# A change to a kernel

A Trainium2 kernel in Tile for eight cores. Each change is traced through the code before it is run; then its result is given, and at the end why.

## The inputs

From the reference program:

~~~python
kernel_name = 'mk_seq_postln_d1_jaxref_r4_0c6e3d'
_drawn_inputs = setup_float32
def setup_float32(seed: int=0):
    np.random.seed(seed)
    _w = jnp.asarray
    def _L0_attn_setup():
        import jax, jax.numpy as jnp
        import numpy as np
        import math
        DIM = 256
        HEADS = 16
        HEAD_DIM = DIM // HEADS
        B, N = (1, 1024)
        key = jax.random.key(0)
        k1, k2, k3, k4 = jax.random.split(key, 4)
        content = jax.random.normal(k1, (B, N, DIM), dtype=jnp.float32)
        Wq = jnp.eye(DIM, dtype=jnp.float32) + 0.02 * jax.random.normal(k2, (DIM, DIM), dtype=jnp.float32)
        Wk = jnp.eye(DIM, dtype=jnp.float32) + 0.02 * jax.random.normal(k3, (DIM, DIM), dtype=jnp.float32)
        Wv = jnp.eye(DIM, dtype=jnp.float32) + 0.02 * jax.random.normal(k4, (DIM, DIM), dtype=jnp.float32)
        return {'content': content, 'Wq': Wq, 'Wk': Wk, 'Wv': Wv}
    _L0_attn_in = _L0_attn_setup()
    def _L0_ffn_setup():
        import jax, jax.numpy as jnp
        import numpy as np
        import math
        DMODEL = 256
        DFF = 1024
        NUM_EXPERTS = 8
        TOPK = 2
        CAP_FACTOR = 1.25
        EPS = 1.1920929e-07
        def _trunc_normal(key, shape, fan_in, scale=1.0):
            std = scale * (1.0 / fan_in) ** 0.5
            return jax.random.truncated_normal(key, -2.0, 2.0, shape, jnp.float32) * std
        key = jax.random.key(0)
        ks = jax.random.split(key, 5)
        return {'x': jax.random.normal(ks[0], (2, 512, DMODEL), jnp.float32), 'router_weight': _trunc_normal(ks[1], (NUM_EXPERTS, DMODEL), DMODEL), 'ff_pre_act_weight': _trunc_normal(ks[2], (NUM_EXPERTS, DFF, DMODEL), DMODEL), 'gate_weight': _trunc_normal(ks[3], (NUM_EXPERTS, DFF, DMODEL), DMODEL), 'ff_post_act_weight': _trunc_normal(ks[4], (NUM_EXPERTS, DMODEL, DFF), DFF)}
    _L0_ffn_in = _L0_ffn_setup()
    _d = {'L0_attn_content': _L0_attn_in['content'], 'L0_attn_Wq': _L0_attn_in['Wq'], 'L0_attn_Wk': _L0_attn_in['Wk'], 'L0_attn_Wv': _L0_attn_in['Wv'], 'L0_ffn_router_weight': _L0_ffn_in['router_weight'], 'L0_ffn_ff_pre_act_weight': _L0_ffn_in['ff_pre_act_weight'], 'L0_ffn_gate_weight': _L0_ffn_in['gate_weight'], 'L0_ffn_ff_post_act_weight': _L0_ffn_in['ff_post_act_weight']}
    _x0 = _d['L0_attn_content']
    _d['L0_attn_content'] = jax.random.normal(jax.random.fold_in(jax.random.key(0), 1), (2, 2048, 256), dtype=_x0.dtype)
    del _x0
    return _d
def setup_float32(seed=0):
    import zlib
    import numpy as np
    out = dict(_drawn_inputs(seed))
    spreads = {}
    factors = {}
    for name, (base, spread) in spreads.items():
        noise = np.random.default_rng([zlib.crc32(name.encode()), seed]).standard_normal(out[name].shape)
        drawn = base * np.exp(spread * noise) if base else spread * noise
        out[name] = jnp.asarray(drawn.astype(out[name].dtype))
    for name, factor in factors.items():
        out[name] = (out[name] * factor).astype(out[name].dtype)
    return out
def setup_inputs():
    return {k: jnp.asarray(v).astype(jnp.bfloat16) for k, v in setup_float32(0).items()}
~~~

## The kernel

This version passes the check below. Parts that the changes do not touch are left out, as marked.

~~~python
import ml_dtypes
import numpy as np
import concourse.bass as bass
import concourse.tile as tile
from concourse import mybir
AF = mybir.ActivationFunctionType
ALU = mybir.AluOpType
AX = mybir.AxisListType
F32 = mybir.dt.float32
BF16 = mybir.dt.bfloat16
I32 = mybir.dt.int32
U32 = mybir.dt.uint32
N = 2048
D = 256
NH = 16
HD = 16
E = 8
DFF = 1024
NQ = 512
# ... lines 20 to 25 stand in the diff
def input_shard_spec():
    e = (("core_a", "core_b", "hbm"), None, None)
    return {
        "L0_attn_content": ("core_a", None, None),
# ... lines 30 to 32 left out
    }
def _consts():
    cb = np.zeros((128, 128 * 3 + W), np.float32)
    cb[:, 0:128] = np.eye(128)
# ... lines 37 to 43 stand in the diff
        cf[32 * h + 16, 136] = 1.0
# ... lines 45 to 63 stand in the diff
        sb = st.enter_context(tc.sbuf_pool(name="sb", bufs=1))
        early_st = ExitStack()
# ... lines 66 to 71 stand in the diff
            return pM.tile([128, 512], F32, name=name, tag="m")
        def psum_b(name):
            return pM.tile([128, 1024], BF16, name=name, tag="m")
        ET = mybir.EngineType
# ... lines 76 to 82 stand in the diff
        wn = {k: cst.tile([128, 2, D], BF16, name="wn" + k) for k in "qkv"}
        def load_x(eng, a):
            eng.dma_start(out=xn[:, 4 * a:4 * a + 4, :],
                          in_=content[0, 512 * a:512 * a + 512, :].rearrange("(t p) d -> p t d", p=128))
# ... lines 87 to 89 left out
        pid = nc.sync.partition_id()
        xq_src = content[0].rearrange("(t p c) d -> c p t d", c=4, p=128)
# ... lines 92 to 98 left out
        nc.gpsimd.dma_start(out=cf[:], in_=cf_d[:])
        load_x(nc.sync, 2)
        load_x(nc.sync, 3)
        rw = cst.tile([8, D], BF16, name="rw")
        nc.gpsimd.dma_start(out=rw[:], in_=ins["L0_ffn_router_weight"][:, :])
        idb = cb[:, 0:128]
        utri = cb[:, 128:256]
        ones = cb[:, 256:384]
        iota1 = cb[:, 384:384 + W]
# ... lines 108 to 114 stand in the diff
        warm = cst.tile([128, 1], F32, name="warm")
        nc.vector.memset(warm[:], 0.0)
        nc.scalar.activation(warm[:], warm[:], AF.Exp)
        def pad_w(k):
            nc.vector.tensor_copy(wp[k][:, :, :, :, 0:HD], wn[k][:].rearrange("p t (g h e) -> p t g h e", g=4, h=4))
        vaug = sb.tile([128, 16, NH, HD + 1], BF16, name="vaug")
        nc.gpsimd.memset(vaug[:, :, :, HD:HD + 1], 1.0)
        v0 = cst.tile([128, 32], BF16, name="v0")
        nc.gpsimd.memset(v0[:], 0.0)
        nc.gpsimd.memset(v0[:, HD:HD + 1], 1.0)
        zz = cst.tile([128, 512], BF16, name="zz")
# ... lines 126 to 141 stand in the diff
                nc.tensor.matmul(ps[:, 0:n], lhsT=wp["q"][:, k, g].rearrange("p h e -> p (h e)"), rhs=xqT[:, k, c0:c0 + n],
                                 start=(k == 0), stop=(k == 1))
            for a in range(2):
                if a and act:
                    nc.scalar.activation(QT[a][g][:, c0:c0 + n], ps[:, 0:n], AF.Identity, scale=cf[:, 178 + a:179 + a])
# ... lines 147 to 152 stand in the diff
            for k in range(2):
                nc.tensor.matmul(ps[:], lhsT=wp["k"][:, k, g].rearrange("p h e -> p (h e)"), rhs=xT[:, k, sl],
                                 start=(k == 0), stop=(k == 1))
            if act:
# ... lines 157 to 162 stand in the diff
                kt = 2 * kp + t
                for k in range(2):
                    nc.tensor.matmul(ps[:, D * t:D * t + D], lhsT=xT[:, k, 128 * kt:128 * kt + 128],
                                     rhs=wn["v"][:, k, :], start=(k == 0), stop=(k == 1))
            nc.vector.tensor_copy(vaug[:, 2 * kp:2 * kp + 2, :, 0:HD],
                                  ps[:].rearrange("p (t h e) -> p t h e", t=2, h=NH))
        mine = early.tile([128, 6144], BF16, name="mine")
        every = sb.tile([128, 8, 6144], BF16, name="every")
# ... lines 171 to 180 left out
        def weight_steps(pre, gate, post):
            for m, t in enumerate((pre, gate)):
                for k in range(2):
                    ps = psum_b("w_ps")
# ... lines 185 to 188 left out
            for a2 in range(2):
                ps = psum_b("w_ps")
# ... lines 191 to 196 left out
            with tc.collective(replica_groups=GROUPS, shared_outs=[every[:]], sems=1) as cc:
                (recv,) = cc.sems
                inc = cc.remote_dma_broadcast_einops(every[:], mine[:], remote_sem=recv, repeat="R p f -> S p R f")
                cc.wait_inc(recv, inc, acquire=[every[:]])
            yield 1
        w_pre = every[:, :, 0:2048].rearrange("p e (k f) -> p e k f", k=2)
        w_gate = every[:, :, 2048:4096].rearrange("p e (k f) -> p e k f", k=2)
        w_post = every[:, :, 4096:6144].rearrange("p e (k f) -> p e k f", k=8)
        rwf = cst.tile([8, D], F32, name="rwf")
        rwT = cst.tile([128, 2, 8], BF16, name="rwT")
# ... lines 207 to 227 left out
            def ensure(self, key):
                while key not in self.done:
                    assert self.step() is not None, key
            def run(self, budget):
                self.hook += 1
                if budget:
                    due = [f for h, f in self.later if h <= self.hook]
                    self.later = [(h, f) for h, f in self.later if h > self.hook]
                    for f in due:
                        budget -= f() or 0
                if self.idle:
                    self.idle -= 1
                    return
                if not budget and not self.light:
                    return
                self.credit = min(self.credit + budget, budget + 300)
                if self.light:
                    self.credit = max(self.credit, 1)
                while self.credit > 0:
                    c = self.step()
                    if c is None:
                        self.credit = 0
                        return
                    self.light = c < 0
                    if c < 0:
                        self.idle = -c - 1
                        self.credit = 0
                        return
                    self.credit -= c
# ... lines 257 to 260 left out
        bg = Background()
        NCHK = len(CHUNKS)
        C0 = [sum(CHUNKS[:j]) for j in range(NCHK)]
        Z = [sb.tile([128, CHUNKS[j] // 128, D], F32, name=f"z{j}") for j in range(NCHK)]
# ... lines 265 to 267 left out
        def emit_qk(j, g, u, a):
            ch = CHUNKS[j]
            s_ = pS.tile([128, 2, 2, ch], F32, name="s", tag="s")
            for b in range(2):
                kt = 2 * u + b
                for i in range(2):
                    r = 64 * i
                    nc.tensor.matmul(s_[:, i, b, :], lhsT=KT[g][r:r + 64, 128 * kt:128 * kt + 128],
# ... lines 276 to 284 stand in the diff
            for b in range(2):
                lo = 32 * (2 * u + b) - C0[j]
                if 0 <= lo < CHUNKS[j]:
                    pm = sb.tile([128, 2, 32], BF16, name="pm", tag="pm", bufs=8)
                    nc.vector.tensor_tensor(out=pm[:], in0=p[:, :, b, lo:lo + 32],
                                            in1=mk[:].unsqueeze(1).broadcast_to([128, 2, 32]), op=ALU.mult)
                    pms[b] = pm
            return pms
        def emit_pv(j, g, u, a, p, first):
            ch = CHUNKS[j]
            y = y_acc
            lo = [32 * (2 * u + b) - C0[j] for b in range(2)]
# ... lines 297 to 310 left out
        def emit_mixed(j, g, u, a, pms):
            y = y_acc
            for b in pms:
                lo = 32 * (2 * u + b) - C0[j]
# ... lines 315 to 319 left out
        def emit_quad_end(j, g):
# ... lines 321 to 324 left out
            def rest():
                pt = psum("yt_ps")
                ptv = pt[:, 0:nt * 256].rearrange("p (t a x) -> p t a x", t=nt, a=2)
                for t in range(nt):
                    for a in range(2):
                        nc.tensor.transpose(ptv[:, t, a, :], ys[:, a, 128 * t:128 * t + 128], idf)
                yt = sb.tile([128, nt, 4, HD + 1], F32, name="yt", tag="yt", bufs=2)
                pair = ptv.rearrange("p t a (i b e) -> p t a i b e", i=2, b=2)
                even = sb.tile([128, nt, 4, HD + 1], F32, name="yte", tag="yte", bufs=2)
# ... lines 334 to 348 stand in the diff
            return rest
        def layernorm(z, nt, outs_, j, tail=False):
            mv = mp.tile([128, nt, 2], F32, name="mv", tag=f"mv{j}", bufs=2)
            stt = mp.tile([128, nt, 6], F32, name="stt", tag=f"stt{j}", bufs=2)
            for t in range(nt):
                nc.vector.bn_stats(out=stt[:, t, :], in_=z[:, t, :])
            for t in range(nt):
                nc.vector.bn_aggr(out=mv[:, t, :], in_=stt[:, t, :])
            yield -1
            v = mp.tile([128, nt], F32, name="lnv", tag=f"lnv{j}", bufs=2)
            nc.vector.tensor_scalar(out=v[:], in0=mv[:, :, 1], scalar1=EPS_LN, scalar2=None, op0=ALU.add)
            sh = mp.tile([128, nt], I32, name="lnsh", tag=f"lnsh{j}", bufs=2)
            nc.vector.tensor_scalar(out=sh[:], in0=v[:].bitcast(I32), scalar1=1, scalar2=None, op0=ALU.logical_shift_right)
            y = mp.tile([128, nt], F32, name="lny", tag=f"lny{j}", bufs=2)
            nc.vector.tensor_scalar(out=y[:].bitcast(I32), in0=sh[:], scalar1=-1.0, scalar2=float(0x5F1FFFF9),
                                    op0=ALU.mult, op1=ALU.add)
            for it, (c1, c2) in enumerate(((-0.703952253, 1.68191391), (-0.5, 1.5))):
                a = mp.tile([128, nt], F32, name="lna", tag=f"lna{j}", bufs=2)
                nc.vector.tensor_tensor(out=a[:], in0=y[:], in1=y[:], op=ALU.mult)
                b = mp.tile([128, nt], F32, name="lnb", tag=f"lnb{j}", bufs=2)
                nc.vector.scalar_tensor_tensor(out=b[:], in0=a[:], scalar=c1, in1=v[:], op0=ALU.mult, op1=ALU.mult)
                y2 = mp.tile([128, nt], F32, name="lny", tag=f"lny{j}", bufs=2)
                nc.vector.scalar_tensor_tensor(out=y2[:], in0=b[:], scalar=c2, in1=y[:], op0=ALU.add, op1=ALU.mult)
                y = y2
                if it == 0:
                    yield -1
            if tail:
                nb = mp.tile([128, nt], F32, name="lnn", tag=f"lnn{j}", bufs=2)
                nc.vector.scalar_tensor_tensor(out=nb[:], in0=mv[:, :, 0], scalar=-1.0, in1=y[:], op0=ALU.mult, op1=ALU.mult)
            for o in outs_:
                for t in range(nt):
                    if tail and t % 2:
                        nc.scalar.activation(o[:, t, :], z[:, t, :], AF.Identity, bias=nb[:, t:t + 1], scale=y[:, t:t + 1])
                    else:
# ... lines 383 to 388 stand in the diff
            ch, nt = CHUNKS[j], CHUNKS[j] // 128
            Wc = SLOTS[ch]
            gx = 512 // Wc // 4 * 4
            def bank(name):
                return tailp["p"].tile([128, 512], F32, name=name, tag="t") if "p" in tailp and name in ("g_ps", "p_ps", "gp_ps") else psum(name)
            def bank_b(name):
                return psum_b(name)
            def evac(o, i, act=True):
                if "p" in tailp and act:
# ... lines 398 to 400 left out
            def T(shape, dt, name, bufs=1):
                tag = {"z2": "x1T", "GW": "G", "x1l": "ob"}.get(name, name)
                shared = tag in ("GWT", "eo", "h", "th", "u", "ob", "x1T")
                return mp.tile(shape, dt, name=f"{name}_{j}", tag=f"{tag}{ch if shared else 'j%d' % j}", bufs=bufs)
# ... lines 405 to 418 left out
            ps = bank_b("x1t_ps")
# ... lines 420 to 426 left out
            lp = bank("lg_ps")
# ... lines 428 to 442 left out
            ixf = T([128, nt, 2], F32, "ixf")
            nc.vector.tensor_copy(ixf[:], idx[:, :, 0:2])
            oh = T([128, nt, 2, 8], F32, "oh")
            nc.vector.tensor_tensor(out=oh[:], in0=iota8.unsqueeze(1).unsqueeze(1).broadcast_to([128, nt, 2, 8]),
                                    in1=ixf[:].unsqueeze(3).broadcast_to([128, nt, 2, 8]), op=ALU.is_equal)
            msk = T([128, nt, 8], BF16, "msk")
            nc.vector.tensor_tensor(out=msk[:], in0=oh[:, :, 0, :], in1=oh[:, :, 1, :], op=ALU.add)
            yield -2
            ex = T([128, nt, 8], F32, "ex")
            nc.scalar.activation(ex[:], df[:], AF.Exp)
            pp = bank("pos_ps")
# ... lines 454 to 457 left out
            wt = T([128, nt, 8], F32, "wt")
            def weights():
                sm = T([128, nt, 1], F32, "sm")
                nc.vector.tensor_reduce(out=sm[:], in_=ex[:], op=ALU.add, axis=AX.X)
                nc.vector.reciprocal(sm[:], sm[:])
                pr = T([128, nt, 2], F32, "pr")
                nc.vector.tensor_tensor(out=pr[:], in0=ex[:, :, 0:2], in1=sm[:].broadcast_to([128, nt, 2]), op=ALU.mult)
                kw = pr
                for r in range(2):
                    dn = T([128, nt, 1], F32, f"dn{r}")
                    nc.vector.tensor_tensor(out=dn[:], in0=kw[:, :, 0:1], in1=kw[:, :, 1:2], op=ALU.add)
                    nc.vector.tensor_scalar(out=dn[:], in0=dn[:], scalar1=EPS, scalar2=None, op0=ALU.max)
                    k2 = T([128, nt, 2], F32, f"kw{r}")
                    nc.vector.reciprocal(dn[:], dn[:])
                    nc.vector.tensor_tensor(out=k2[:], in0=kw[:], in1=dn[:].broadcast_to([128, nt, 2]), op=ALU.mult)
                    kw = k2
                    yield
                wt2 = T([128, nt, 2, 8], F32, "wt2")
                nc.vector.tensor_tensor(out=wt2[:], in0=oh[:], in1=kw[:].unsqueeze(3).broadcast_to([128, nt, 2, 8]), op=ALU.mult)
# ... lines 477 to 482 stand in the diff
                nc.vector.tensor_tensor(out=G[:, :, e0:e0 + 4],
                                        in0=iota1[:, 0:Wc].unsqueeze(1).unsqueeze(1).broadcast_to([128, nt, 4, Wc]),
                                        in1=posb[:, :, e0:e0 + 4].broadcast_to([128, nt, 4, Wc]), op=ALU.is_equal)
                if e0 == 0:
                    yield -1
            pos = T([128, nt, 8], F32, "pos")
            nc.vector.tensor_copy(pos[:], posb[:, :, :, 0])
# ... lines 490 to 501 left out
            for e0 in range(0, 8, gx):
                for k in range(2):
                    ps = bank("xe_ps")
# ... lines 505 to 516 left out
            def gw_t(t):
                ps = bank_b("gw_ps")
                for e in range(8):
                    nc.tensor.transpose(ps[0:Wc, 128 * e:128 * e + 128], GW[:, t, e, :], idb)
                evac(GWT[:, t].rearrange("p e c -> p (e c)"), ps[0:Wc, :])
                return 1024
            side = []
            for t in range(nt):
                for e0 in (0, 4):
                    side.append(lambda t=t, e0=e0: gw_build(t, e0))
                    if A == 2:
                        side += [lambda: 1] * 3
            if A > 2:
# ... lines 530 to 535 stand in the diff
            def finish_round(e, a0, gp, pp):
                if a0 == 0:
                    hs[e] = T([128, 8, Wc], BF16, "h", bufs=2)
                h = hs[e]
                th = T([128, A * Wc], BF16, "th", bufs=2)
                if A > 2:
                    nc.scalar.activation(th[:], gp, AF.Silu)
                    nc.vector.tensor_tensor(out=h[:, a0:a0 + A, :].rearrange("p a w -> p (a w)"), in0=th[:], in1=pp,
# ... lines 544 to 568 left out
            for e in range(8):
                for a0 in range(0, 8, A):
                    if A == 2:
                        ps = bank("gp_ps")
                        gp, pp = ps[:, 0:2 * Wc], ps[:, 256:256 + 2 * Wc]
                    else:
                        gp, pp = bank("g_ps")[:, 0:A * Wc], bank("p_ps")[:, 0:A * Wc]
# ... lines 576 to 605 left out
            yield nt * 2 * D
            state[j] = "combined"
            z2 = T([128, nt, D], F32, "z2")
            for t in range(nt):
                nc.vector.tensor_tensor(out=z2[:, t, :], in0=cp[:, t, :], in1=x1[:, t, :], op=ALU.add)
            yield -1
            ob = T([128, nt, D], BF16, "ob")
# ... lines 613 to 619 stand in the diff
                for t in range(nt):
                    cc.wait_inc(cc.sems[t], inc, acquire=[rc[:, t]])
            for t in range(nt):
# ... lines 623 to 629 stand in the diff
                nc.tensor.matmul(wps[:], lhsT=zz[:, 0:128], rhs=zz[:], start=True, stop=True)
            pad_w("k")
            xpose(xn, xT, 0)
            pad_w("q")
            xpose(xq, xqT, 0, 2)
# ... lines 635 to 641 stand in the diff
                if what[0] == "x":
                    xpose(xn, xT, 4 * i)
                elif what[0] == "v":
                    proj_v(i)
# ... lines 646 to 651 stand in the diff
            xpose(xq, xqT, 2, 2)
            yield 512
            wts = load_w()
            for g in range(1, 4):
                proj_q(g)
                yield 1024
                for a in range(4):
# ... lines 659 to 667 stand in the diff
                bg.done.add(("v", i))
                yield 1024
            router_w()
            yield 64
        def open_mp():
            nonlocal mp
            if mp is None:
# ... lines 675 to 681 stand in the diff
        man.__enter__()
        mp = None
        bg.gens.append(prologue())
        units = []
# ... lines 686 to 692 left out
        ptile, masks = {}, {}
# ... lines 694 to 716 left out
        def quad_end():
# ... lines 718 to 720 left out
            rest = emit_quad_end(j, g)
# ... lines 722 to 725 left out
            if g == 3:
                def start_moe():
                    open_mp()
                    bg.gens.append(moe(j, 2))
                bg.later.append((bg.hook + 3, start_moe))
        for n in range(L + 2):
            s_ = None
            if n < L:
# ... lines 734 to 739 stand in the diff
                do_pv((n - 3, n - 2))
            if n < 10:
                bg.run(1000)
            elif n < 64:
                bg.run(640)
# ... lines 745 to 751 stand in the diff
        ps_st.close()
        tailp["p"] = st.enter_context(tc.psum_pool(name="pT", bufs=4, reuse_waits="tile"))
        last = moe(NCHK - 1, 4)
        for quota in (0, 0, 5, 2, 1, 1, 1) + (2,) * 99:
# ... lines 756 to 758 left out
            while quota > 0 and state.get(NCHK - 2) != "combined":
                c = bg.step()
                if c is None:
                    break
                quota -= 1
        while state.get(NCHK - 2) != "combined":
            bg.step()
# ... lines 766 to 768 stand in the diff
~~~

## The check

Each version is built for the chip and then run in the instruction-level simulator with its race detector on. The run must end, and the outputs must be finite and agree with the reference within bounds. A version can fail by a data race, a semaphore race, a deadlock, NaN or inf, wrong values, a read of memory that it has not written, or a refusal by the build. The simulator fills memory that was never written with NaN and refuses most reads of bytes that still belong to an earlier tile. Tile gives a tile its slot at its first write; tiles of one tag take their slots in the order in which the code first writes them, while other ready work may be reordered; a deadlock over slots is found when the kernel is built. The race detector takes semaphore waits and drains, with what follows from them, as order. Queue order serves between TensorE's matmuls and transposes, except in the row-tile case below; on another engine it does not order a compute instruction's write after an earlier compute instruction's read, whatever the distance. It also counts as data races, when nothing orders them, two engines on one PSUM bank and 32-partition quadrant, reads included; two matmuls from different row tiles of one tiling mode into one bank and quadrant; and two Pool instructions in which different Q7 cores both read or both write the same 16 partitions, the cores being counted from each operand's start partition. A wait on an engine's compute instruction covers its earlier compute instructions. Most reads of SBUF or PSUM bytes last written under another tensor's name are refused, padding included.

## Change 1, to the kernel above

~~~diff
--- before.py
+++ after.py
@@ -20,6 +20,11 @@
 CHUNKS = (256, 256)
 SLOTS = {256: 104, 128: 64}
 W = 104
+CF = 204
+SHIFT = 50.0
+LIM = 120.0
+REC_MAX = 1e30
+CAP = 1280.0
 EPS_LN = 1e-5
 EPS = 1.1920929e-07
 GROUPS = [list(range(8))]
@@ -37,7 +42,7 @@
     cb[:, 128:256] = np.triu(np.ones((128, 128)), 1)
     cb[:, 256:384] = 1.0
     cb[:, 384:384 + W] = np.arange(1, W + 1)[None]
-    cf = np.zeros((128, 144 + 36), np.float32)
+    cf = np.zeros((128, CF), np.float32)
     cf[:, 0:128] = np.eye(128)
     cf[:, 128:136] = np.arange(8)[None]
     for h in range(4):
@@ -45,19 +50,28 @@
         for i in range(17):
             cf[32 * h + i, 144 + 17 * (h // 2) + i] = 1.0
         cf[32 * h:32 * h + 32, 178 + h % 2] = 1.0
+        cf[32 * h:32 * h + 32, 180 + h] = 1.0
+    cf[:, 184] = -SHIFT
+    cf[:, 185:197] = -1.0
     k = np.arange(128)[:, None]
     i = np.arange(32)[None]
     mk = np.stack([(k <= 4 * i + c) for c in range(4)]).astype(np.float32)
     b = ml_dtypes.bfloat16
-    return cb.astype(b), cf, mk.astype(b)
+    cq = np.zeros((8, 128, 8), np.float32)
+    for c in range(8):
+        for t in range(4):
+            cq[c, :, t] = 4 * (128 * t + np.arange(128)) + c % 4
+            cq[c, :, 4 + t] = cq[c, :, t] + 2048 * (c // 4)
+    return cb.astype(b), cf, mk.astype(b), cq
 def kernel(tc, ins, outs):
     nc = tc.nc
     out = outs[0]
     content = ins["L0_attn_content"]
-    cbn, cfn, mkn = _consts()
+    cbn, cfn, mkn, cqn = _consts()
     cb_d = nc.inline_tensor(cbn, name="const_b")
     cf_d = nc.inline_tensor(cfn, name="const_f")
     mk_d = nc.inline_tensor(mkn, name="const_m")
+    cq_d = nc.inline_tensor(cqn, name="const_q")
     from contextlib import ExitStack
     with ExitStack() as st:
         cst = st.enter_context(tc.sbuf_pool(name="cst", bufs=1))
@@ -66,6 +80,7 @@
         early = early_st.enter_context(tc.sbuf_pool(name="early", bufs=1))
         pY = st.enter_context(tc.psum_pool(name="pY", bufs=1))
         pM = st.enter_context(tc.psum_pool(name="pM", bufs=3))
+        mp_st = ExitStack()
         ps_st = ExitStack()
         pS = ps_st.enter_context(tc.psum_pool(name="pS", bufs=2))
         def psum(name):
@@ -76,7 +91,7 @@
         man0 = tc.manual_schedule(engines={ET.PE, ET.Activation, ET.DVE, ET.Pool, ET.SP})
         man0.__enter__()
         cb = cst.tile([128, 384 + W], BF16, name="cb")
-        cf = cst.tile([128, 180], F32, name="cf")
+        cf = cst.tile([128, CF], F32, name="cf")
         mk = cst.tile([128, 32], BF16, name="mk")
         xn = early.tile([128, 16, D], BF16, name="xn")
         xq = sb.tile([128, 4, D], BF16, name="xq")
@@ -108,7 +123,15 @@
         idf = cf[:, 0:128]
         iota8 = cf[:, 128:136]
         kbias = cf[:, 136:137]
-        sel = cf[:, 144:178]
+        hsel = cf[:, 180:184]
+        shift = cf[:, 184:185]
+        limit = cf[0:1, 185:197]
+        sc = cst.tile([128, 12], F32, name="sc")
+        nc.vector.memset(sc[:], 0.25)
+        kmx = cst.tile([128, 4], F32, name="kmx")
+        kq = cst.tile([128, 4], F32, name="kq")
+        qmx = cst.tile([128, 8], F32, name="qmx")
+        recs = cst.tile([128, 64], F32, name="recs")
         wp = {k: cst.tile([128, 2, 4, 4, 32], BF16, name="wp" + k) for k in "kq"}
         for k in "kq":
             nc.vector.memset(wp[k][:], 0.0)
@@ -126,16 +149,32 @@
         nc.vector.memset(zz[:], 0.0)
         xT = early.tile([128, 2, N], BF16, name="xT")
         xqT = early.tile([128, 2, NQ], BF16, name="xqT")
-        def xpose(src, dst, t0, nt=4):
+        def xpose(src, dst, t0, nt=4, mid=lambda: None):
             ps = psum_b("xt_ps")
             pv = ps[:, 0:256 * nt].rearrange("p (k t c) -> p k t c", k=2, t=nt)
             for t in range(nt):
                 for k in range(2):
                     nc.tensor.transpose(pv[:, k, t, :], src[:, t0 + t, 128 * k:128 * k + 128], idb)
+            mid()
             nc.vector.tensor_copy(dst[:, :, 128 * t0:128 * t0 + 128 * nt],
                                   ps[:, 0:256 * nt].rearrange("p (k n) -> p k n", k=2))
         KT = [sb.tile([128, N], BF16, name=f"KT{g}") for g in range(4)]
         QT = [[sb.tile([128, NQ], BF16, name=f"QT{a}{g}") for g in range(4)] for a in range(2)]
+        def absmax(o, i):
+            nc.vector.tensor_reduce(out=o, in_=i, op=ALU.max, axis=AX.X, apply_absolute_value=True)
+        def bound(col, n, km, qm):
+            prod = sb.tile([128, 2, 4], BF16, name="bprod", tag="bprod", bufs=2)
+            nc.vector.scalar_tensor_tensor(out=prod[:, 0:n, :], in0=hsel.unsqueeze(1).broadcast_to([128, n, 4]), scalar=km,
+                                           in1=qm.unsqueeze(2).broadcast_to([128, n, 4]), op0=ALU.mult, op1=ALU.mult)
+            def rest():
+                ps = psum("b_ps")
+                nc.tensor.matmul(ps[:, 0:4 * n], lhsT=ones, rhs=prod[:, 0:n, :].rearrange("p n h -> p (n h)"),
+                                 start=True, stop=True)
+                mx = sb.tile([128, 2], F32, name="bmx", tag="bmx", bufs=2)
+                nc.vector.tensor_reduce(out=mx[:, 0:n], in_=ps[:, 0:4 * n].rearrange("p (n h) -> p n h", h=4), op=ALU.max, axis=AX.X)
+                nc.vector.tensor_scalar(out=sc[:, col:col + n], in0=mx[:, 0:n], scalar1=4 * LIM, scalar2=0.25,
+                                        op0=ALU.is_le, op1=ALU.mult)
+            return rest
         def proj_q(g, c0=0, n=NQ, act=False):
             ps = psum("q_ps")
             for k in range(2):
@@ -147,6 +186,8 @@
                 else:
                     nc.vector.tensor_scalar(out=QT[a][g][:, c0:c0 + n], in0=ps[:, 0:n], scalar1=cf[:, 178 + a:179 + a],
                                             scalar2=None, op0=ALU.mult)
+            j0 = c0 // 256
+            absmax(qmx[:, 2 * g + j0:2 * g + j0 + n // 256], ps[:, 0:n].rearrange("p (j c) -> p j c", c=256))
         def proj_k(g, a, act=False):
             ps = psum("k_ps")
             sl = slice(512 * a, 512 * a + 512)
@@ -157,6 +198,16 @@
                 nc.scalar.activation(KT[g][:, sl], ps[:], AF.Identity, bias=kbias)
             else:
                 nc.vector.tensor_scalar(out=KT[g][:, sl], in0=ps[:], scalar1=kbias, scalar2=None, op0=ALU.add)
+            if g == 0:
+                absmax(kmx[:, a:a + 1], ps[:])
+        def kmax(g):
+            if g == 0:
+                absmax(kq[:, 0:1], kmx[:])
+                return
+            f1 = sb.tile([128, 1024], BF16, name="kf", tag="kf")
+            nc.gpsimd.tensor_tensor(out=f1[:], in0=KT[g][:, 0:1024], in1=KT[g][:, 1024:2048], op=ALU.abs_max)
+            nc.gpsimd.tensor_tensor(out=f1[:, 0:512], in0=f1[:, 0:512], in1=f1[:, 512:1024], op=ALU.abs_max)
+            absmax(kq[:, g:g + 1], f1[:, 0:512])
         def proj_v(kp):
             ps = psum("v_ps")
             for t in range(2):
@@ -276,9 +327,10 @@
                                      rhs=QT[a][g][r:r + 64, C0[j]:C0[j] + ch], start=True, stop=True,
                                      skip_group_check=True)
             return s_
-        def emit_exp(j, s_):
+        def emit_exp(j, g, u, s_):
             p = sb.tile([128, 2, 2, CHUNKS[j]], BF16, name="p", tag="p", bufs=5)
-            nc.scalar.activation(p[:], s_[:], AF.Exp, scale=0.25)
+            col = u // 2 if j == 0 and g == 0 else 4 + 2 * g + j
+            nc.scalar.activation(p[:], s_[:], AF.Exp, scale=sc[:, col:col + 1], bias=shift)
             return p
         def emit_mask(j, u, p):
             pms = {}
@@ -334,15 +386,16 @@
                 ytv = yt[:].rearrange("p t (i a) e -> p t i a e", i=2)
                 evv = even[:].rearrange("p t (i a) e -> p t i a e", i=2)
                 for a in range(2):
-                    nc.vector.tensor_copy(evv[:, :, :, a, :], pair[:, :, a, :, 0, 0:HD + 1])
+                    nc.vector.tensor_scalar(out=evv[:, :, :, a, :], in0=pair[:, :, a, :, 0, 0:HD + 1], scalar1=1e-36,
+                                            scalar2=None, op0=ALU.add)
                 for a in range(2):
                     nc.vector.tensor_tensor(out=ytv[:, :, :, a, :], in0=pair[:, :, a, :, 1, 0:HD + 1], in1=evv[:, :, :, a, :],
                                             op=ALU.add)
-                rec = sb.tile([128, nt, 4, 1], F32, name="rec", tag="rec", bufs=2)
-                nc.vector.reciprocal(rec[:], yt[:, :, :, HD:HD + 1])
+                rec = recs[:, 32 * j + 8 * g:32 * j + 8 * g + 8].rearrange("p (t h o) -> p t h o", t=nt, o=1)
+                nc.vector.reciprocal(rec, yt[:, :, :, HD:HD + 1])
                 zs = Z[j][:, :, 64 * g:64 * g + 64]
                 nc.vector.tensor_tensor(out=zs.rearrange("p t (h e) -> p t h e", h=4), in0=yt[:, :, :, 0:HD],
-                                        in1=rec[:].broadcast_to([128, nt, 4, HD]), op=ALU.mult)
+                                        in1=rec.broadcast_to([128, nt, 4, HD]), op=ALU.mult)
                 t0 = C0[j] // 128
                 nc.vector.tensor_tensor(out=zs, in0=zs, in1=xq[:, t0:t0 + nt, 64 * g:64 * g + 64], op=ALU.add)
                 return 1000
@@ -383,6 +436,36 @@
                         nc.vector.tensor_scalar(out=o[:, t, :], in0=z[:, t, :], scalar1=mv[:, t, 0:1], scalar2=y[:, t:t + 1],
                                                 op0=ALU.subtract, op1=ALU.mult)
         tailp = {}
+        routed = {}
+        def flag_send():
+            pay = mp.tile([128, 12], BF16, name="pay")
+            cnt = mp.tile([128, 2, 8], F32, name="cnt")
+            top = mp.tile([128, 4], F32, name="top")
+            for j, (msk, posb) in routed.items():
+                nc.vector.tensor_reduce(out=cnt[:, j, :], in_=msk[:].rearrange("p t e -> p e t"), op=ALU.add, axis=AX.X)
+                nc.vector.tensor_reduce(out=top[:, j:j + 1], in_=posb[:].rearrange("p t e o -> p (t e o)"), op=ALU.max, axis=AX.X)
+            nc.vector.tensor_reduce(out=top[:, 2:3], in_=recs[:], op=ALU.max, axis=AX.X)
+            nc.vector.tensor_reduce(out=top[:, 3:4], in_=sc[:], op=ALU.min, axis=AX.X)
+            nc.vector.tensor_tensor(out=pay[:, 0:8], in0=cnt[:, 0, :], in1=cnt[:, 1, :], op=ALU.add)
+            nc.vector.tensor_scalar(out=pay[:, 8:10], in0=top[:, 0:2], scalar1=float(W), scalar2=None, op0=ALU.is_gt)
+            nc.vector.tensor_scalar(out=pay[:, 10:11], in0=top[:, 2:3], scalar1=REC_MAX, scalar2=None, op0=ALU.is_gt)
+            nc.vector.tensor_scalar(out=pay[:, 11:12], in0=top[:, 3:4], scalar1=0.2, scalar2=None, op0=ALU.is_lt)
+            pall = mp.tile([128, 8, 12], BF16, name="pall")
+            with tc.collective(replica_groups=GROUPS, shared_outs=[pall[:]], sems=1) as cc:
+                inc = cc.remote_dma_broadcast_einops(pall[:], pay[:], remote_sem=cc.sems[0], repeat="R p f -> S p R f")
+                cc.wait_inc(cc.sems[0], inc, acquire=[pall[:]])
+            state["pall"] = pall
+        def flag_calc():
+            ps = psum("f_ps")
+            nc.tensor.matmul(ps[0:1, 0:96], lhsT=ones[:, 0:1], rhs=state["pall"][:].rearrange("p r f -> p (r f)"),
+                             start=True, stop=True)
+            tot = mp.tile([1, 12], F32, name="tot")
+            nc.vector.tensor_reduce(out=tot[:], in_=ps[0:1, 0:96].rearrange("p (r f) -> p f r", r=8), op=ALU.add, axis=AX.X)
+            nc.vector.tensor_tensor(out=tot[:], in0=tot[:], in1=limit, op=ALU.is_gt)
+            fl = mp.tile([1, 1], I32, name="fl")
+            nc.vector.tensor_reduce(out=fl[:], in_=tot[:], op=ALU.max, axis=AX.X)
+            state["flag"] = fl
+            return 100
         state = {}
         FFN = 1
         def moe(j, A):
@@ -477,6 +560,7 @@
                 nc.vector.tensor_tensor(out=wt[:], in0=wt2[:, :, 0, :], in1=wt2[:, :, 1, :], op=ALU.add)
             ppv = pp[:, 0:8 * nt].rearrange("p (t e) -> p t e", t=nt)
             posb = T([128, nt, 8, 1], BF16, "posb")
+            routed[j] = (msk, posb)
             nc.vector.scalar_tensor_tensor(out=posb[:, :, :, 0], in0=ppv, scalar=1.0, in1=msk[:], op0=ALU.add, op1=ALU.mult)
             G = T([128, nt, 8, Wc], BF16, "G")
             for e0 in (0, 4):
@@ -530,6 +614,8 @@
                 side += [lambda: 1] * 4
             for t in range(nt):
                 side.append(lambda t=t: gw_t(t))
+            if A > 2:
+                side += [flag_send] + [lambda: 1] * 5 + [flag_calc]
             eo = T([Wc, 8, D], BF16, "eo")
             hs = {}
             pend = []
@@ -613,7 +699,182 @@
             yield from layernorm(z2, nt, [ob], j, A > 2)
             yield -1
             rc = mp.tile([128, nt, 8, D], BF16, name=f"rc{j}", tag=f"rc{ch}", bufs=1)
-            pieces = [[t] for t in range(nt)] if A > 2 else [list(range(nt))]
+            store(j, ob, rc, nt)
+            yield 1
+        def slow():
+            def ptail(name):
+                return tailp["p"].tile([128, 512], F32, name=name, tag="t")
+            def run(gen):
+                for _ in gen:
+                    pass
+            T = lambda shape, dt, name, bufs=1: mp.tile(shape, dt, name="s_" + name, bufs=bufs)
+            pid_ = nc.sync.partition_id()
+            x0 = T([128, 4, D], BF16, "x0")
+            nc.sync.dma_start(out=x0[:], in_=xq_src[bass.ds(pid_ % 4, 1)].rearrange("o p t d -> (o p) t d"))
+            cq = T([128, 8], F32, "cq")
+            nc.sync.dma_start(out=cq[:], in_=cq_d[bass.ds(pid_, 1)].rearrange("o p i -> (o p) i"))
+            it_i = T([128, 512], I32, "it_i")
+            nc.gpsimd.iota(it_i[:], pattern=[[1, 512]], base=0, channel_multiplier=0)
+            it = T([128, 512], F32, "it")
+            nc.vector.tensor_copy(it[:], it_i[:])
+            ap_st = ExitStack()
+            ap = ap_st.enter_context(tc.sbuf_pool(name="slow_attn", bufs=1))
+            cm = ap.tile([128, N], BF16, name="cm")
+            for t in range(4):
+                zt = Z[t // 2][:, t % 2, :]
+                for a in range(4):
+                    nc.vector.tensor_scalar(out=cm[:, 512 * a:512 * a + 512], in0=it[:], scalar1=512.0 * a,
+                                            scalar2=cq[:, t:t + 1], op0=ALU.add, op1=ALU.is_le)
+                for h in range(NH):
+                    g, i, qa = h // 4, h % 4 // 2, h % 2
+                    r = 64 * i
+                    sps = [ptail("sl_s") for _ in range(4)]
+                    mx = T([128, 4], F32, "mx", 2)
+                    for a in range(4):
+                        nc.tensor.matmul(sps[a][:], lhsT=QT[qa][g][r:r + 64, 128 * t:128 * t + 128],
+                                         rhs=KT[g][r:r + 64, 512 * a:512 * a + 512], start=True, stop=True)
+                        nc.vector.tensor_reduce(out=mx[:, a:a + 1], in_=sps[a][:], op=ALU.max, axis=AX.X)
+                    mb = T([128, 1], F32, "mb", 2)
+                    nc.vector.tensor_reduce(out=mb[:], in_=mx[:], op=ALU.max, axis=AX.X)
+                    nc.vector.tensor_scalar(out=mb[:], in0=mb[:], scalar1=-0.25, scalar2=None, op0=ALU.mult)
+                    p = ap.tile([128, N], BF16, name="p", bufs=2)
+                    den = T([128, 4], F32, "den", 2)
+                    for a in range(4):
+                        nc.scalar.activation(p[:, 512 * a:512 * a + 512], sps[a][:], AF.Exp, scale=0.25, bias=mb[:, 0:1],
+                                             accum_out=den[:, a:a + 1])
+                    dn = T([128, 1], F32, "dn", 2)
+                    nc.vector.tensor_reduce(out=dn[:], in_=den[:], op=ALU.add, axis=AX.X)
+                    nc.vector.reciprocal(dn[:], dn[:])
+                    nc.vector.tensor_tensor(out=p[:], in0=p[:], in1=cm[:], op=ALU.mult)
+                    pt = ap.tile([128, 16, 128], BF16, name="pt", bufs=2)
+                    for a in range(2):
+                        ps = psum_b("sl_t")
+                        for b in range(8):
+                            k = 8 * a + b
+                            nc.tensor.transpose(ps[:, 128 * b:128 * b + 128], p[:, 128 * k:128 * k + 128], idb)
+                        nc.vector.tensor_copy(pt[:, 8 * a:8 * a + 8, :].rearrange("p a c -> p (a c)"), ps[:])
+                    yp = psum("sl_y")
+                    for k in range(16):
+                        nc.tensor.matmul(yp[:, 0:HD], lhsT=pt[:, k, :], rhs=vaug[:, k, h, 0:HD], start=(k == 0), stop=(k == 15))
+                    nc.vector.tensor_scalar(out=zt[:, HD * h:HD * h + HD], in0=yp[:, 0:HD], scalar1=dn[:, 0:1], scalar2=None,
+                                            op0=ALU.mult)
+                nc.vector.tensor_tensor(out=zt, in0=zt, in1=x0[:, t, :], op=ALU.add)
+            ap_st.close()
+            xt2 = T([128, 2, 4, 128], BF16, "xt2")
+            wt = T([128, 4, 8], F32, "wt")
+            wm = T([128, 4, 8], F32, "wm")
+            for j in range(2):
+                run(layernorm(Z[j], 2, [Z[j]], j))
+                for t in (2 * j, 2 * j + 1):
+                    z = Z[j][:, t % 2, :]
+                    hi = T([128, D], BF16, "hi")
+                    nc.vector.tensor_copy(hi[:], z)
+                    lo = T([128, D], BF16, "lo")
+                    nc.vector.tensor_tensor(out=lo[:], in0=z, in1=hi[:], op=ALU.subtract)
+                    ps = psum_b("sl_x")
+                    for s_, src in enumerate((hi, lo)):
+                        for k in range(2):
+                            nc.tensor.transpose(ps[:, 256 * s_ + 128 * k:256 * s_ + 128 * k + 128], src[:, 128 * k:128 * k + 128], idb)
+                    lot = T([128, 2, 128], BF16, "lot")
+                    nc.vector.tensor_copy(xt2[:, :, t, :], ps[:, 0:256].rearrange("p (k c) -> p k c", k=2))
+                    nc.vector.tensor_copy(lot[:], ps[:, 256:512].rearrange("p (k c) -> p k c", k=2))
+                    lp = psum("sl_l")
+                    for k in range(2):
+                        nc.tensor.matmul(lp[:, 0:8], lhsT=xt2[:, k, t, :], rhs=rwT[:, k, :], start=(k == 0), stop=False)
+                    for k in range(2):
+                        nc.tensor.matmul(lp[:, 0:8], lhsT=lot[:, k, :], rhs=rwT[:, k, :], start=False, stop=(k == 1))
+                    lg = T([128, 8], F32, "lg")
+                    nc.vector.tensor_copy(lg[:], lp[:, 0:8])
+                    srt = T([128, 8], F32, "srt")
+                    nc.vector.max(out=srt[:], in_=lg[:])
+                    idx = T([128, 8], U32, "idx")
+                    nc.vector.max_index(out=idx[:], in_max=srt[:], in_values=lg[:])
+                    ixf = T([128, 2], F32, "ixf")
+                    nc.vector.tensor_copy(ixf[:], idx[:, 0:2])
+                    ex = T([128, 8], F32, "ex")
+                    nc.vector.tensor_scalar(out=ex[:], in0=srt[:], scalar1=srt[:, 0:1], scalar2=None, op0=ALU.subtract)
+                    nc.scalar.activation(ex[:], ex[:], AF.Exp)
+                    sm = T([128, 1], F32, "sm")
+                    nc.vector.tensor_reduce(out=sm[:], in_=ex[:], op=ALU.add, axis=AX.X)
+                    nc.vector.reciprocal(sm[:], sm[:])
+                    pr = T([128, 2], F32, "pr")
+                    nc.vector.tensor_scalar(out=pr[:], in0=ex[:, 0:2], scalar1=sm[:, 0:1], scalar2=None, op0=ALU.mult)
+                    ds = T([128, 1], F32, "ds")
+                    nc.vector.tensor_reduce(out=ds[:], in_=pr[:], op=ALU.add, axis=AX.X)
+                    nc.vector.tensor_scalar(out=ds[:], in0=ds[:], scalar1=EPS, scalar2=None, op0=ALU.max)
+                    nc.vector.reciprocal(ds[:], ds[:])
+                    nc.vector.tensor_scalar(out=pr[:], in0=pr[:], scalar1=ds[:, 0:1], scalar2=None, op0=ALU.mult)
+                    oh = T([128, 2, 8], F32, "oh")
+                    ow = T([128, 2, 8], F32, "ow")
+                    for r in range(2):
+                        nc.vector.tensor_scalar(out=oh[:, r, :], in0=iota8, scalar1=ixf[:, r:r + 1], scalar2=None, op0=ALU.is_equal)
+                        nc.vector.tensor_scalar(out=ow[:, r, :], in0=oh[:, r, :], scalar1=pr[:, r:r + 1], scalar2=None, op0=ALU.mult)
+                    nc.vector.tensor_tensor(out=wt[:, t, :], in0=ow[:, 0, :], in1=ow[:, 1, :], op=ALU.add)
+                    nc.vector.tensor_tensor(out=oh[:, 0, :], in0=oh[:, 0, :], in1=oh[:, 1, :], op=ALU.add)
+                    nc.vector.scalar_tensor_tensor(out=wm[:, t, :], in0=oh[:, 0, :], scalar=-1.0, in1=wt[:, t, :], op0=ALU.add, op1=ALU.add)
+            wall = T([128, 8, 4, 8], F32, "wall")
+            with tc.collective(replica_groups=GROUPS, shared_outs=[wall[:]], sems=1) as cc:
+                inc = cc.remote_dma_broadcast_einops(wall[:].rearrange("p r t e -> p r (t e)"), wm[:].rearrange("p t e -> p (t e)"),
+                                                     remote_sem=cc.sems[0], repeat="R p f -> S p R f")
+                cc.wait_inc(cc.sems[0], inc, acquire=[wall[:]])
+            wd = nc.dram_tensor("weights_by_expert", [8, 8, NQ], F32)
+            for e in range(8):
+                for r in range(8):
+                    nc.sync.dma_start(out=wd[e, r].rearrange("(t p) -> p t", p=128), in_=wall[:, r, :, e])
+            rank = T([128, 2, 4, 8], F32, "rank")
+            nc.vector.tensor_scalar(out=it[:], in0=it[:], scalar1=4.0, scalar2=None, op0=ALU.mult)
+            with tc.sbuf_pool(name="slow_rank", bufs=1) as rp:
+                for hf in range(2):
+                    for t in range(4):
+                        before = rp.tile([128, 4, 512], BF16, name="before")
+                        for r in range(4):
+                            nc.vector.tensor_scalar(out=before[:, r, :], in0=it[:], scalar1=float(2048 * hf + r),
+                                                    scalar2=cq[:, 4 + t:5 + t], op0=ALU.add, op1=ALU.is_lt)
+                        for e in range(8):
+                            wb = rp.tile([128, 4, 512], F32, name="wb", bufs=2)
+                            nc.sync.dma_start(out=wb[:], in_=wd[e, 4 * hf:4 * hf + 4, :].partition_broadcast(128))
+                            tie = rp.tile([128, 4, 512], BF16, name="tie")
+                            nc.vector.scalar_tensor_tensor(out=tie[:], in0=wb[:], scalar=wm[:, t, e:e + 1], in1=before[:],
+                                                           op0=ALU.is_equal, op1=ALU.mult)
+                            nc.vector.scalar_tensor_tensor(out=tie[:], in0=wb[:], scalar=wm[:, t, e:e + 1], in1=tie[:],
+                                                           op0=ALU.is_gt, op1=ALU.add)
+                            nc.vector.tensor_reduce(out=rank[:, hf, t, e:e + 1], in_=tie[:].rearrange("p r i -> p (r i)"),
+                                                    op=ALU.add, axis=AX.X)
+            kw = T([128, 4, 8], F32, "kw")
+            nc.vector.tensor_tensor(out=kw[:], in0=rank[:, 0], in1=rank[:, 1], op=ALU.add)
+            nc.vector.scalar_tensor_tensor(out=kw[:], in0=kw[:], scalar=CAP, in1=wt[:], op0=ALU.is_lt, op1=ALU.mult)
+            ws = T([128, 4, 1], F32, "ws")
+            nc.vector.tensor_reduce(out=ws[:], in_=kw[:], op=ALU.add, axis=AX.X)
+            nc.vector.tensor_scalar(out=ws[:], in0=ws[:], scalar1=EPS, scalar2=None, op0=ALU.max)
+            nc.vector.reciprocal(ws[:], ws[:])
+            nc.vector.tensor_tensor(out=kw[:], in0=kw[:], in1=ws[:].broadcast_to([128, 4, 8]), op=ALU.mult)
+            with tc.sbuf_pool(name="slow_ffn", bufs=1) as fp:
+                for e in range(8):
+                    h = fp.tile([128, 8, 512], BF16, name="h", bufs=2)
+                    for a in range(8):
+                        gp, pp = ptail("sl_g"), ptail("sl_p")
+                        for dst, w_ in ((gp, w_gate), (pp, w_pre)):
+                            for k in range(2):
+                                nc.tensor.matmul(dst[:], lhsT=w_[:, e, k, 128 * a:128 * a + 128],
+                                                 rhs=xt2[:, k].rearrange("p t c -> p (t c)"), start=(k == 0), stop=(k == 1))
+                        th = fp.tile([128, 512], BF16, name="th", bufs=2)
+                        nc.scalar.activation(th[:], gp[:], AF.Silu)
+                        nc.vector.tensor_tensor(out=h[:, a, :], in0=th[:], in1=pp[:], op=ALU.mult)
+                    for t in range(4):
+                        op = psum("sl_o")
+                        for a in range(8):
+                            nc.tensor.matmul(op[:, 0:D], lhsT=h[:, a, 128 * t:128 * t + 128], rhs=w_post[:, e, a, :],
+                                             start=(a == 0), stop=(a == 7))
+                        zt = Z[t // 2][:, t % 2, :]
+                        nc.vector.scalar_tensor_tensor(out=zt, in0=op[:, 0:D], scalar=kw[:, t, e:e + 1], in1=zt,
+                                                       op0=ALU.mult, op1=ALU.add)
+            with tc.sbuf_pool(name="slow_out", bufs=1) as op_:
+                for j in range(2):
+                    ob = op_.tile([128, 2, D], BF16, name="ob", bufs=2)
+                    run(layernorm(Z[j], 2, [ob], j))
+                    rc = op_.tile([128, 2, 8, D], BF16, name="rc", bufs=2)
+                    store(j, ob, rc, 2)
+        def store(j, ob, rc, nt):
             with tc.collective(replica_groups=GROUPS, shared_outs=[rc[:]], sems=nt) as cc:
                 for t in range(nt):
                     inc = cc.remote_dma_broadcast_einops(rc[:, t], ob[:, t], remote_sem=cc.sems[t], repeat="R p f -> S p R f")
@@ -623,7 +884,6 @@
                 for b in range(2):
                     dst = out[b].rearrange("(t p c) d -> t p c d", p=128, c=4)[C0[j] // 128 + t]
                     nc.sync.dma_start(out=dst, in_=rc[:, t, 4 * b:4 * b + 4, :])
-            yield 1
         def startup():
             wps = psum("warm_ps")
             for _ in range(6):
@@ -635,7 +895,8 @@
             proj_k(0, 0, act=True)
             bg.done.add(("k", 0, 0))
             proj_q(0, 0, 256, act=True)
-            xpose(xn, xT, 4)
+            b0 = bound(0, 1, kmx[:, 0:1], qmx[:, 0:1])
+            xpose(xn, xT, 4, mid=b0)
         def prologue():
             for what in "k1 v0 v1 x2 v2 k2 x3 v3 k3".split():
                 i = int(what[1])
@@ -646,6 +907,7 @@
                     bg.done.add(("v", i))
                 else:
                     proj_k(0, i)
+                    bound(i, 1, kmx[:, i:i + 1], qmx[:, 0:1])()
                     bg.done.add(("k", 0, i))
                 yield 1024
             nc.vector.tensor_copy(rwf[:], rw[:])
@@ -659,9 +921,15 @@
                     proj_k(g, a)
                     bg.done.add(("k", g, a))
                     yield 1024
+                kmax(g)
+                yield 1
+                bound(4 + 2 * g, 2, kq[:, g:g + 1], qmx[:, 2 * g:2 * g + 2])()
+                bg.done.add(("s", g))
                 if g == 1:
                     proj_q(0, 256, 256)
+                    kmax(0)
                     yield 512
+                    bound(5, 1, kq[:, 0:1], qmx[:, 1:2])()
                     yield from weight_steps(*wts)
             for i in range(4, 8):
                 proj_v(i)
@@ -675,7 +943,7 @@
                 while bg.step() is not None:
                     pass
                 early_st.close()
-                mp = st.enter_context(tc.sbuf_pool(name="mp", bufs=1, reuse_waits="tile"))
+                mp = mp_st.enter_context(tc.sbuf_pool(name="mp", bufs=1, reuse_waits="tile"))
         startup()
         man0.__exit__(None, None, None)
         man = tc.manual_schedule(engines={ET.PE, ET.Activation, ET.DVE})
@@ -734,6 +1002,8 @@
                 ahead = units[min(n + 2, L - 1)]
                 if ahead[0] == 0 and n:
                     bg.ensure(("k", ahead[1], ahead[2] // 2))
+                    if ahead[1]:
+                        bg.ensure(("s", ahead[1]))
                 j, g, u, a, first, last = units[n]
                 s_ = emit_qk(j, g, u, a)
             if n % 2:
@@ -745,7 +1015,7 @@
             elif n < L:
                 bg.run(1500 * (1 - n % 2))
             if n < L:
-                ptile[n] = emit_exp(j, s_)
+                ptile[n] = emit_exp(j, g, u, s_)
         do_mixed()
         quad_end()
         bg.flush_later()
@@ -766,3 +1036,8 @@
         for c in last:
             bg.step()
         man.__exit__(None, None, None)
+        rv = nc.values_load(state["flag"][0:1, 0:1], min_val=0, max_val=1)
+        mp_st.close()
+        with tc.If(rv > 0):
+            with tc.sbuf_pool(name="slow", bufs=1) as mp:
+                slow()
~~~

### Trace

1. Hunks in order.
 - Constants CF=204, SHIFT, LIM, REC_MAX and CAP; `cf` widened to 204 columns: 180:184 head selector, 184 = -50, 185:197 = -1; a new inline tensor `cq`.
 - `mp_st`, a new ExitStack.
 - Tiles `sc`, `kmx`, `kq`, `qmx`, `recs` in `cst`; `sel` removed.
 - `xpose` gains `mid`; `absmax`, `bound` and `kmax` are added; `proj_q` and `proj_k` gain reductions from PSUM.
 - `emit_exp` takes `scale=sc[:, col]`, `bias=shift`.
 - `rest()` adds 1e-36 and keeps reciprocals in `recs`.
 - `flag_send` and `flag_calc` (a collective, a matmul, a flag); `slow()`; `store()` factored out.
 - startup, prologue and main loop call `bound`; `mp` goes to `mp_st`; the tail has `values_load`, `mp_st.close()` and `tc.If`.

2. `cf` width. The highest column used is `cf[0:1, 185:197]`, below 204. `limit` is [1,12] at partition 0, and `tot` is [1,12] at partition 0, so both SBUF inputs start in quadrant 0. Columns 180+h are written for rows 32h..32h+31. `sel` is removed; the old code using 144:178 is not in a printed use, and the left-out lines cannot be checked for it. The shapes close.

3. `sc` columns. `memset(sc, 0.25)` covers 12. Writers: `bound(0,1)`, `bound(i,1)` for i=1..3, `bound(4+2g,2)` for g=1..3 giving 6..11, and `bound(5,1)`. Column 4 keeps 0.25. Readers in `emit_exp`: j=0, g=0 uses u//2, with u in 0..7, so 0..3; otherwise 4+2g+j, so j=1, g=0 reads 5, g=1 reads 6 and 7, g=3 reads 10 and 11. Every read column has a writer. Is each written first in program order? Column 0 comes from startup `mid=b0`. Column i comes before `bg.done.add(("k",0,i))`, which `ensure(("k", 0, u//2))` demands. For g≥1 `ensure(("s", g))` covers it. Column 5 is written in the g==1 round of the prologue, before j=1 begins, since g=2 needs `("s",2)`, which lies later in the same generator. This closes in emission order.

4. `ensure` with `("s", g)` uses `ahead`, two units early, and `ahead[0] == 0`. For j=0 this reaches all g. `self.done` is shared with bg.done. `n` nonzero is required, and units 0..2 are g=0, whose first column is written in startup. Unit 1's `ahead` is unit 3, and units 0 to 2 have u≤1 if u advances by one per a; two a per u only lowers it. So u//2=0.

5. `kmx` and `qmx`. `proj_k(0,a)` writes `kmx[:, a]` for g==0. `proj_q(0,0,256)` writes `qmx[:, 0:1]`; `ps[:, 0:256]` viewed as j=1, c=256. `proj_q(g)` writes two columns at 2g. `proj_q(0,256,256)` has j0=1, column 1. `kmax(0)` runs in round g==1, after the prologue list has run proj_k(0,1..3). Then `kq[:, 0:1]` is written before `bound(5,...)`. Read-before-write closes. In `proj_q` with act=True, a=1 goes to ScalarE and a=0 and absmax to VectorE, all on one PSUM bank: cross-engine same-bank accesses are ordered by Tile's dependency tracking, and the existing a=0/a=1 pair already sits on two engines.

6. `bound` operands. `scalar_tensor_tensor` has in0 hsel [128,n,4], in1 qm [128,n,4], scalar km [128,1], all fp32 SBUF at partition 0. qm is [128,n] unsqueezed at 2, broadcast to 4. Output is bf16 `prod[:, 0:n, :]`. The matmul of `ones` bf16 by bf16 prod into a 'm' bank, N = 4 or 8. `mid=b0` allocates "b_ps" while "xt_ps" is held: pM has bufs=3, so two banks are held. PSUM: pY plus 3 plus pS of 2 × [128,2,2,256] fp32 = 4 KiB each = 4 banks; nothing grows. `mx` is then reduced from PSUM on VectorE. Does the b_ps slot wait on something later? It reuses the slot of a tile released by already-emitted work; no cycle.

7. Scale test: mx ≤ 4·LIM = 480. A product of max|k| and max|q| per partition summed over the 32 rows of a head. K has the extra column `kbias` (row 32h+16 = 1) but Q there is zero from padded weights; `kmx` is taken from `ps` without the bias. For g≥1 `KT` carries 1 at that row; q is 0 there, so the product is 0. With unit normals, k and q about 4 at maximum, 16 dims × about 16 = 256 or less, near 3.5² ×16 ≈ 200 to 280; below 480. Even a false trip would only set sc to 0 and the flag, leading to `slow`.

8. SHIFT numerics. exp(0.25·s − 50): q·k with q≈k≈x for the diagonal gives |x|² ≈ 16 to 45, /4 = 4 to 11. So exp runs from about e^-60 to e^-38: 1e-26 to 1e-17. bf16 and fp32 hold these. The sums include `v0` ones in the denominator column. Reciprocal ≤ about 1e26, below REC_MAX 1e30. Is 1e-36 negligible? Against 1e-22, yes. `recs` is fully written: j in 0..1, g 0..3, 8 columns, 32j+8g ends at 64. Products of y (1e-22) and rec (1e22) are normal. The left-out PV lines might hold something scale dependent, which cannot be seen.

9. ScalarE `scale=sc[:, col:col+1]` and `bias=shift` are [128,1] pointers, fp32; both legal. The wait for sc is a cross-engine dependency on VectorE, tracked.

10. `kmax` on Pool: `tensor_tensor` with bf16, op abs_max, both SBUF. Is Pool in `man`? `man` schedules PE, Activation and DVE only, so Pool is ordered freely with dependencies. The second Pool op reads f1 and writes f1[:, 0:512] in place over equal positions; partitions are the same cores' own. `kf` has one slot; g=1,2,3 reuse it, tracked. Whether Pool supports ALU abs_max the Trainium skill does not say.

11. `flag_send`. `routed` holds (msk, posb) for j=0 and 1. Both tiles come from `T` with tags "msk"+"j%d", not shared, bufs=1, so both live until read. `routed[j]` for the earlier j is set before `last` reaches its side list; with A=4 for j=1 its side runs after moe(1)'s posb. Does j=0 have its posb by then? The quota loop starts `last` while j=0 may be in progress, but j=0 started far earlier in the main loop. `side` items are called by left-out lines; `flag_send` returns None. `gw_t` returns 1024 and `lambda: 1` returns 1. What of `gw_build`, called from a lambda? Its lines are left out, so a None return's handling is not visible; pending functions use `f() or 0` in `run`, but that is another list. Left out; not guessed at.

12. Low precision: `tensor_reduce` with add into `cnt` fp32 is fine. `pay` bf16: counts up to 512 per core summed per partition are ≤ 4; fine. The `pall` matmul reads [128,96] bf16 by `ones[:, 0:1]`, out [1,96]. `tot` fp32 then `is_gt` limit. The limit is −1 for all 12 columns, not CAP for 0:8 and 0 for 8:12. Is every `tot` ≥ 0? Counts sum to nonnegatives, flags too. So `tot > -1` is always 1, `fl` = 1, and `If(rv > 0)` always takes `slow()`. That forces the slow path: a deliberate test of it, with the outputs rewritten.

13. So `slow` must be right. T pool: `mp` inside the If is rebound by `as mp` in `kernel`, and `slow` reads `mp` by closure; `open_mp` has `nonlocal mp`, so the same variable. `state["flag"]` lives in the old `mp`, loaded before `mp_st.close()`. `layernorm` uses tags lna etc. in the new pool. Space: every 96 KiB, Z 4 KiB, KT 16, QT 8, vaug 8.5; slow_ffn h 16 KiB; slow_rank before 4, wb 16, tie 4; slow_attn 4+8+8=20. The freed `mp` and early space hold these.

14. Attention in `slow`: four `sl_s` from pT with bufs=4; the next head's wait for release by exp, fine. KT bias row multiplies Q zero. The tile contracts 64 rows with QT[qa] zeroing the other head: h%2 picks a, and 178+a covers rows with h%2=a; consistent. Max over all keys, exp, `den` over all keys, mask after: the mask follows the normalisation, yet `dn` is the unmasked sum. Fast path: denominators come from p with ones in `v0` and `vaug`; emit_pv is left out, but a `v0` having only a ones column adds the denominator of masked keys too. Consistent with softmax before mask.

15. `accum_out=den[:, a:a+1]` and bf16 p: fine. `mx` slots bufs 2. Positions: cq[c,:,t] = 4(128t+p)+c%4, matching xq_src's c ordering. `is_le` key index ≤ query: right. `vaug[:, k, h]` keys 128k+p: right.

16. Rank: `wd` rows (e, r, 512), token 4·i + r%4 + 2048·hf; `it` becomes 4i. `cq[:, 4+t]` global index; `before` is strictly less. `wm` = oh − 1 + wt: routed gives wt, others −1. `wt` in (0,1]: compared within 8 ranks; ties by index. Capacity 1.25·4096·2/8 = 1280: CAP matches. `tie` values 0/1 in bf16, sum ≤ 8192 in fp32. `wd` written by sync DMAs and read by sync DMAs: tracked by Tile if dram_tensor is tracked; `nc.dram_tensor`, not a pool tile. The Tile tracking of RAW on tensors is stated without restriction to tiles.

17. `out` is written by `store` twice, WAW on DRAM likewise tracked. `wall[:, r, :, e]` to `(t p) -> p t`: 4-byte elements, 512 descriptors, legal. FFN accumulates into Z, which is x1 after in-place layernorm; `layernorm(Z, Z)` scales z per t in place, elementwise. `slow` runs `sl_o` with its start flags in one bank. The collective inside an `If`: every core takes it as the flag is identical.

18. Forecast: the −1 limits make the slow path run on purpose, and its arithmetic agrees with the reference. The riskiest access is the collective and DRAM round trip through `wd` inside `tc.If`, closed by `cc.wait_inc(..., acquire=[wall[:]])` and Tile's dependency tracking. No printed line gives a certain failure; a pass is the likelier result, with builder refusal (Pool abs_max) and a race behind it.

Verdict before the run: it passes the check (chance of passing: 63 in 100).

### Result

The version was refused by the build.

~~~text
AssertionError: tensor_tensor on nc.gpsimd: abs_max with in0 dt.bfloat16, in1 dt.bfloat16 and out dt.bfloat16 has no Pool-engine datapath: with a floating-point out the Pool engine runs only pow, or add, subtract and mult on floating-point inputs (neuron-cc: NCC_IBIR766 "the Pool engine only supports pow/add/subtract/mult for float TensorTensor", or NCC_IXCG966 / NCC_IXCG083 when in0 is a 32- or 64-bit integer); use nc.vector.tensor_tensor
~~~

## Trying a fix

The message refuses a `tensor_tensor` on `nc.gpsimd` with `abs_max`, in0, in1 and out all bfloat16. With a floating-point output that engine runs only pow, or add, subtract and mult on floating-point inputs. The change brings this in with `kmax`: `f1` and `KT[g]` are BF16, and both Pool lines fold with `op=ALU.abs_max`, first the halves of `KT[g]`, then the halves of `f1`. Step 10 left this support open. `kmax(g)` returns early for g = 0, so the first build of the Pool lines comes from the prologue's round g = 1. A repair can supply the same maximum on an engine that has the operation. Both lines need it, since the second would be refused next. VectorE keeps the fold and the message names it; the other printed Pool compute lines use memset or an integer iota.

~~~diff
--- before.py
+++ after.py
@@ -206,6 +206,6 @@
                 return
             f1 = sb.tile([128, 1024], BF16, name="kf", tag="kf")
-            nc.gpsimd.tensor_tensor(out=f1[:], in0=KT[g][:, 0:1024], in1=KT[g][:, 1024:2048], op=ALU.abs_max)
-            nc.gpsimd.tensor_tensor(out=f1[:, 0:512], in0=f1[:, 0:512], in1=f1[:, 512:1024], op=ALU.abs_max)
+            nc.vector.tensor_tensor(out=f1[:], in0=KT[g][:, 0:1024], in1=KT[g][:, 1024:2048], op=ALU.abs_max)
+            nc.vector.tensor_tensor(out=f1[:, 0:512], in0=f1[:, 0:512], in1=f1[:, 512:1024], op=ALU.abs_max)
             absmax(kq[:, g:g + 1], f1[:, 0:512])
         def proj_v(kp):
~~~

Both folds now run on VectorE, ahead of the `absmax` that reads `f1`, so the refused operation is gone and the values stay the same. No tile is added and the space total is unchanged; the in-place fold writes exactly the positions of its first input. The remaining risk is what the early refusal hid: the flag collective, `values_load` and the whole of `slow()`, which the limits of -1 always select. Chance of passing: 66 in 100.

The patched version stopped with an error in the simulator.

~~~text
concourse.bass_interp.WorkerFailure: Worker process crashed during simulation: 1 (exit code 1), 2 (exit code 1), 3 (exit code 1), 4 (exit code 1), 5 (exit code 1), 6 (exit code 1), 7 (exit code 1), 8 (exit code 1)
Worker 1 raised NotImplementedError: DVE TensorTensor wait:S[DVE_88]>=63 out=[dt.bfloat16@kf_588_set:[[1024, 128], [1, 1024]]] in=[dt.bfloat16@KT1_160_set:[[2048, 128], [1, 1024]], dt.bfloat16@KT1_160_set+1024:[[2048, 128], [1, 1024]]] op=AluOpType.abs_max  update:S[DVE_88]++1 layer=timed_kernel: abs_max has no VectorE implementation on trn2 (neuron-cc rejects it); use GpSimd
(The other workers' errors are in this exception's `raised`, and on stderr.)
~~~

### A second try, on top of the first

The first refusal is gone, but the first patch fell short: its diagnosis of the Pool lines held, while its claim that VectorE has the operation was wrong. Worker 1 stops at a DVE TensorTensor with `abs_max`, output `kf` of 1024 bfloat16 elements and inputs `KT1` at offsets 0 and 1024: the first fold of `kmax(1)`, in the prologue's round g = 1. The message says `abs_max` has no VectorE implementation on trn2. Its advice of GpSimd meets the first refusal for bfloat16, so neither engine takes this fold, and the second fold has the same fault. The repair must give each partition's largest magnitude in `kq[:, g:g+1]` without `abs_max`. The change's own `absmax` does that by `tensor_reduce` with max and `apply_absolute_value=True`; applied to all 2048 columns of `KT[g]` it replaces both folds.

~~~diff
--- before.py
+++ after.py
@@ -205,8 +205,5 @@
                 absmax(kq[:, 0:1], kmx[:])
                 return
-            f1 = sb.tile([128, 1024], BF16, name="kf", tag="kf")
-            nc.vector.tensor_tensor(out=f1[:], in0=KT[g][:, 0:1024], in1=KT[g][:, 1024:2048], op=ALU.abs_max)
-            nc.vector.tensor_tensor(out=f1[:, 0:512], in0=f1[:, 0:512], in1=f1[:, 512:1024], op=ALU.abs_max)
-            absmax(kq[:, g:g + 1], f1[:, 0:512])
+            absmax(kq[:, g:g + 1], KT[g][:])
         def proj_v(kp):
             ps = psum("v_ps")
~~~

No printed line uses `ALU.abs_max` any more. The reduce gives the same value as the folds, a maximum being exact in any grouping, and `absmax` already precedes this point in the VectorE order through `proj_q` and `proj_k` in `startup`. The tile `kf`, 2 KiB per partition, goes away. The flag collective and `slow()` with its rank and expert loops remain, where a race or a wrong value could yet show. Chance of passing: 68 in 100.

The patched version passed the check.

The run confirms that the build and the simulator accept one `absmax` over `KT[g]` in place of both folds, and that the outputs, which `slow()` writes last, meet the bounds; the patched version was not run on a chip. That the reduce gives the folds' value rests on the arithmetic: `kq` reaches only `sc`, and no printed line of `slow()` reads `sc`. The patch cures the fault for the check. It gives up the folding on Pool: the whole maximum for g = 1 to 3 now falls to VectorE. With every limit at -1, the run does not test a flag of 0, and `slow()` overwrites the outputs of the fast path before they are compared.

## Why change 1 failed

Two rules decide the case, both from the messages. With a floating-point output, Pool's `tensor_tensor` runs only pow, or add, subtract and mult on floating-point inputs. VectorE has no `abs_max` for `tensor_tensor` on trn2, so a change of engine alone cannot save the fold. Before the change, the printed `nc.gpsimd` calls were `memset` and `dma_start`, with no arithmetic, and no printed line used `abs_max`.

On a chip. The build refuses this version, so no program exists and nothing reaches a chip.

The trace in hindsight. Step 10 reached the exact instruction, settled the in-place overlap and the slot reuse, and left open whether Pool takes the op; step 18 listed "builder refusal (Pool abs_max)" only as a residual. What the printed code did show: these were the only printed Pool `tensor_tensor` instructions, and the rest of the visible `nc.gpsimd` calls are `memset`, `dma_start` and `iota`. An op with no precedent on that engine should have weighed more.

The first try made the same slip on VectorE: it took the first message's advice as proof that the engine has `abs_max`. The form already in the change, `tensor_reduce` with `apply_absolute_value=True`, was the safer choice, and the patched version passes with it.

Step 12 read the `limit` of -1 correctly: `tot` is never negative, so the flag is always 1. Step 1 says that the main loop calls `bound`; the printed calls stand in `startup` and `prologue`, and the main loop gains `bg.ensure(("s", ahead[1]))`. Step 4 is wrong that units 0 to 2 have u at most 1 if u advances with every unit: unit 2 would then have u = 2 and read column 1. Its conclusion needs two units per u, and the lines that fill `units` are left out. Neither slip bears on the refusal.

To carry over. When a change puts an elementwise `tensor_tensor` on Pool, check the ALU op against the operand dtypes: with a floating-point output only pow, or add, subtract and mult on floating-point inputs, is accepted, so `abs_max` on bf16 is refused. Check the op on the engine it is moved to as well: VectorE's `tensor_tensor` has no `abs_max` on trn2, while a `tensor_reduce` with max and `apply_absolute_value=True` passes.
